# A change to a kernel

A Trainium2 kernel in raw Bass. Each change is traced through the code before it is run; then its result is given, and at the end why.

## The inputs

From the reference program:

~~~python
kernel_name = 'mk_xattn_seq_d2_seqx_r2_f949a3'
~~~

The reference program's inputs, by name, type and shape:

~~~text
x: float32 [8, 100, 640]
ctx_2048: float32 [8, 722, 1024]
fside_S_0: float32 [100]
L0_xattn_Wq: float32 [640, 640]
L0_xattn_Wk: float32 [640, 1024]
L0_xattn_Wv: float32 [640, 1024]
L0_xattn_Wk_ip: float32 [640, 1024]
L0_xattn_Wv_ip: float32 [640, 1024]
L0_xattn_Wo: float32 [640, 640]
L0_xattn_bo: float32 [640]
L1_xattn_Wq: float32 [640, 640]
L1_xattn_Wk: float32 [1024, 640]
L1_xattn_Wv: float32 [1024, 640]
L1_xattn_Wk_ip: float32 [1024, 640]
L1_xattn_Wv_ip: float32 [1024, 640]
L1_xattn_Wout: float32 [640, 640]
L1_xattn_bout: float32 [640]
~~~

## The kernel

This version passes the check below. Parts that the changes do not touch are left out, as marked.

~~~python
from contextlib import ExitStack
import concourse.bass as bass
import numpy as np
from concourse import mybir
ALU = mybir.AluOpType
ACT = mybir.ActivationFunctionType
AX = mybir.AxisListType
F32 = mybir.dt.float32
F32R = mybir.dt.float32r
F16 = mybir.dt.float16
BF16 = mybir.dt.bfloat16
I32 = mybir.dt.int32
P = 128
B, S, C, CC = 8, 100, 640, 1024
TOK = 722
H, D = 20, 32
TEXT = 77
IP = TOK - TEXT
LAYERS = 2
HG = P // D
G = H // HG
KT = CC // P
CT = C // P
NT = 6
ODD = IP - (NT - 1) * P
ODDS = B * ODD
TW = ODDS + B * TEXT
TT = 5
IPO = 96
KW = IPO + IP
SW = KW + 1
N0, N1 = 323, 322
MAXW = IPO + N0
ROWSTEP = 512 - IPO
Q4 = HG * S
QPW = G * Q4 + 32
QHW = G * S + 32
VS = 2 * D + 2
PW = Q4 + 32
MT = B * S // 2
STEPS = B * G
QK = KT // 4
QW = QK * C
CB = 10400
ORDER = (0, 2, 1, 3)
SC = float(D) ** -0.5
SEM = 0.5
TINY = 1e-30
VSC = 2.0 ** -25
TOP = 2.0 ** 14
TOPQ = 2.0 ** 2
SHIFT = 2.0 ** 12
EXP_BITS = 0x7F800000
LOWEST = -3.0e38
POOL_LOW = (1, 3, 5)
def ip_cols(j):
    return (0, P) if j == 0 else (IPO + ODD + (j - 1) * P, IPO + ODD + j * P)
def xattn_pair_kernel(nc, ctx_d, text_d, x_d, w_d, wq_d, wo_d, bias_d, mask_d, const_d, sel_d, kd, qd, vd, cd, out_d):
    with ExitStack() as stack:
        def sb(name, shape, dt):
            return stack.enter_context(nc.sbuf_tensor(name, shape, dt))
        def psum(name, shape, dt=F32):
            return stack.enter_context(nc.psum_tensor(name, shape, dt))
        def sem(name):
            return stack.enter_context(nc.semaphore(name))
        w_hl = sb("w_hl", [P, 2, 2, KT, C], F16)
        cbuf = sb("cbuf", [P, 2, CB], F16)
        raw = sb("raw", [P, KT * TW], F32)
        t_hl = sb("t_hl", [P, 2, KT, TW], F16)
        qo = sb("qo", [P, CT, B * S], F32)
        extra = sb("extra", [P, CT * MT], F32)
        def c_part(b, m):
            return cbuf[:, b, m * KT * IP:(m + 1) * KT * IP].rearrange("p (k t) -> p k t", k=KT)
        ctx_raw = raw[:, 0:KT * IP].rearrange("p (k t) -> p k t", k=KT)
        text_raw = raw[:, :].rearrange("p (k t) -> p k t", k=KT)
        slots = [cbuf[:, 1, 2 * n * QW:2 * (n + 1) * QW].bitcast(F32) for n in range(4)]
        wq = cbuf[:, 0, 0:2 * CT * C].bitcast(F32).rearrange("p (k n) -> p k n", k=CT)
        x_late = cbuf[:, 0, 2 * CT * C:2 * CT * (C + MT)].bitcast(F32).rearrange("p (c t) -> p c t", c=CT)
        x_first = extra[:, :].rearrange("p (c t) -> p c t", c=CT)
        wo = (raw[:, 0:CT * C].rearrange("p (k n) -> p k n", k=CT), wq)
        x_raw = raw[:, CT * C:CT * (C + MT)].rearrange("p (c t) -> p c t", c=CT)
        xq = ((x_first, x_late), (x_first, x_raw))
        sizes = [2 * (NT + 1) * HG * VS // 2, 3 * Q4, 2 * HG * D, IP + 1, C, NT * PW, QHW, HG * KW,
                 QPW, G * TEXT]
        ends = [int(e) for e in np.cumsum([0] + sizes)]
# ... lines 86 to 91 left out
        acc = acc[0:S].rearrange("s (b h d) -> s b h d", b=2, h=HG)
        khl = khl.bitcast(F16)[:, 0:2 * IP].rearrange("p (m t) -> p m t", m=2)
        p_hi, p_lo = (pp[:, m * NT * PW // 2:(m + 1) * NT * PW // 2].bitcast(F16).rearrange("p (t q) -> p t q", t=NT)
                      for m in range(2))
# ... lines 96 to 102 left out
        vt = [arena[:, text_w + 2 * kt_w + n * vt_w:text_w + 2 * kt_w + (n + 1) * vt_w].bitcast(F16)
              .rearrange("p (h v) -> p h v", v=VS) for n in range(2)]
        semq = [raw[0:S, n * IP:(n + 1) * IP] for n in range(2)]
        ti = raw[:, 2 * IP:3 * IP]
        sem_lo = [raw[0:S, 3 * IP + n * SW // 2:3 * IP + (n + 1) * SW // 2].bitcast(BF16) for n in range(2)]
        junk = raw[0:S, 3 * IP + SW:3 * IP + SW + (IP + 1) // 2].bitcast(BF16)[:, 0:IP]
        sem_hi = sb("sem_hi", [S, 2, SW], F32R)
        const = sb("const", [P, P], F32)
        ident = const[:, 0:P]
        ident16 = sb("ident16", [P, P], F16)
        ident_r = sb("ident_r", [S, S], F32R)
        bias = sb("bias", [P, LAYERS, CT], F32)
        mask = sb("mask", [S, LAYERS], F32)
        mx = sb("mx", [S, 2, HG], F32)
        mxh = sb("mxh", [S, P + 4 * HG], F16)
# ... lines 118 to 144 left out
        st = psum("st", [P, 2, 512])
        pv = psum("pv", [P, 2, 512])
        const_in, ready, sel_in = sem("const_in"), sem("ready"), sem("sel_in")
        x_in, wq_in, wo_in = (sem("x_in0"), sem("x_in1")), sem("wq_in"), sem("wo_in")
        text_in, t_parts, t_chain, t_high, t_scaled = (sem("text_in"), sem("t_parts"), sem("t_chain"), sem("t_high"),
                                                       sem("t_scaled"))
        t_low = (sem("t_low_even"), sem("t_low_odd"))
        w_in = [sem(f"w_in{n}") for n in range(4)]
        w_parts, w_chain, w_high, w_low = sem("w_parts"), sem("w_chain"), sem("w_high"), sem("w_low")
        ctx_in, ctx_parts, ctx_chain, ctx_high, ctx_scaled = (sem("ctx_in"), sem("ctx_parts"), sem("ctx_chain"),
                                                              sem("ctx_high"), sem("ctx_scaled"))
        ctx_low = (sem("ctx_low_even"), sem("ctx_low_odd"))
        c_out, c_load = (sem("c_out0"), sem("c_out1")), (sem("c_load0"), sem("c_load1"))
        bank_full, bank_free = (sem("bank_full0"), sem("bank_full1")), (sem("bank_free0"), sem("bank_free1"))
        kt_high, kt_low, kt_out = sem("kt_high"), sem("kt_low"), (sem("kt_out0"), sem("kt_out1"))
        vt_high, vt_low, vt_out = sem("vt_high"), sem("vt_low"), (sem("vt_out0"), sem("vt_out1"))
        tile_pads, odd_unit_ok, odd_at, odd_scaled, odd_placed = (sem("tile_pads"), sem("odd_unit_ok"), sem("odd_at"),
                                                                  sem("odd_scaled"), sem("odd_placed"))
        q_parts, q_chain, q_hi_ok, q_lo_ok, qw_out = (sem("q_parts"), sem("q_chain"), sem("q_hi_ok"), sem("q_lo_ok"),
                                                      sem("qw_out"))
        qp_in, kp_in, vt_in = ((sem(f"{n}0"), sem(f"{n}1")) for n in ("qp_in", "kp_in", "vt_in"))
        kthl_in = sem("kthl_in")
        row_full, row_free = sem("row_full"), sem("row_free")
        k_full, k_high, k_low, kw_out = sem("k_full"), sem("k_high"), sem("k_low"), sem("kw_out")
        v_full, v_high, v_low = sem("v_full"), sem("v_high"), sem("v_low")
        units_ok, scale_steps, row_scale, back_ok, zeroed, pads = (sem("units_ok"), sem("scale_steps"), sem("row_scale"),
                                                                   sem("back_ok"), sem("zeroed"), sem("pads"))
        probs, semq_ok, sem_ok, mxh_ok = sem("probs"), sem("semq_ok"), sem("sem_ok"), sem("mxh_ok")
        s_full, p_high, p_low = sem("s_full"), sem("p_high"), (sem("p_low_dve"), sem("p_low_pool"))
        pv_tile, pv_read, norm, o_sum = sem("pv_tile"), sem("pv_read"), sem("norm"), sem("o_sum")
        y_out = sem("y_out")
        def need(eng, s, n):
            if n > 0:
                eng.wait_ge(s, n)
        def split_done(eng, r):
            for s in ctx_low:
                eng.wait_ge(s, (r + 1) * KT // 2)
        def on_pool(j):
            return j in POOL_LOW
        def low_done(eng, u, j):
            if j < 0:
                u, j = u - 1, j + NT
            if u >= 0:
                mine = [t for t in range(NT) if on_pool(t) == on_pool(j)]
                eng.wait_ge(p_low[on_pool(j)], u * len(mine) + mine.index(j) + 1)
        first_use = []
        for l in range(LAYERS):
            first_use += [("out", l - 1, 0, c) for c in range(CT)] if l else []
            first_use += [("q", l, 0, c) for c in range(CT)]
# ... lines 194 to 197 left out
            first_use += [("vt", l, t, c) for t in range(TT) for c in range(2)] + [("odd", l, 0, c) for c in range(2)]
        first_use += [("out", LAYERS - 1, half, c) for half in range(2) for c in range(CT)]
        USE = {name: n for n, name in enumerate(first_use)}
        def bank_ready(eng, *name):
            n = USE[name]
            need(eng, bank_free[n % 2], n // 2)
            return banks[n % 2], bank_full[n % 2]
        def bank_filled(eng, *name):
            n = USE[name]
            eng.wait_ge(bank_full[n % 2], n // 2 + 1)
            return banks[n % 2], bank_free[n % 2]
        def bank_done(eng, *name):
            n = USE[name]
            eng.wait_ge(bank_free[n % 2], n // 2 + 1)
        row_names = []
        for l in range(LAYERS):
            row_names += [("oT", STEPS - 1)] if l else []
            row_names += [("w", l, 0)] + ([] if l else [("text",)]) + [("w", l, 1), ("w", l, 2)]
# ... lines 216 to 218 left out
            for i in range(B):
                for g in range(G):
# ... lines 221 to 226 left out
                    if u + 1 < (l + 1) * STEPS:
                        row_names += [("max", u + 1, h) for h in range(HG)] + [("shift", u + 1)]
        row_names.append(("oT", LAYERS * STEPS - 1))
        ROW = {name: n for n, name in enumerate(row_names)}
        def row_ready(eng, *name):
            need(eng, row_free, ROW[name])
        def row_filled(eng, *name):
            eng.wait_ge(row_full, ROW[name] + 1)
        def row_done(eng, *name):
            eng.wait_ge(row_free, ROW[name] + 1)
        def placed(n, each):
            return each * (n // 2 + 1)
        def q_rows(r):
            return qo[:, :, r % B * S:(r % B + 1) * S]
        def q_col(g, h):
            return (h * G + g) * S
        def exists(u, l):
            return u < (l + 1) * STEPS
        block = stack.enter_context(nc.Block())
        @block.sync
        def _(sp):
            def place_q(r):
                sp.wait_ge(q_lo_ok, r + 1)
                if r >= 2:
                    sp.wait_ge(qp_in[r % 2], placed(r - 2, 48))
                    sp.wait_ge(s_full, NT * G * (r - 1))
                sp.dma_start(qd[r % 2], qhl[:, :, 0:G * S]).then_inc(qw_out, 16)
# ... lines 254 to 257 left out
            def place_k(n):
                b, g = n // G % B, n % G
                sp.wait_ge(k_low, 2 * n + 2)
                sp.dma_start(kd[b, g, :, :, IPO:KW], khl).then_inc(kw_out, 16)
                sp.wait_ge(kw_out, 16 * (n + 1))
                need(sp, s_full, NT * (n - 1))
                for m, part in enumerate((0, 0, 1)):
                    sp.dma_start(kp[m * D:(m + 1) * D, n % 2],
                                 kd[b, g, :, part].rearrange("(h d) t -> d h t", h=HG)).then_inc(kp_in[n % 2], 16)
            def place_vt(n):
                b, g = n // G % B, n % G
                need(sp, pv_tile, NT * (n - 1))
                sp.dma_start(vst[0:TEXT, n % 2, 0], vd[b * TEXT:(b + 1) * TEXT, g * HG:(g + 1) * HG]
                             ).then_inc(vt_in[n % 2], 16)
            def place_odd(r):
                b = r % B
                need(sp, odd_scaled, r)
                sp.dma_start(odd_in[IPO:IPO + ODD, :], odd_v[b * ODD:(b + 1) * ODD, :]).then_inc(odd_at, 16)
            def place_kt(i):
                if i:
                    row_done(sp, "logit", i - 1)
                for m in range(2):
                    sp.dma_start(kthl[:, m], kd[i, :, :, m, 0:TEXT].rearrange("g p t -> p g t")).then_inc(kthl_in, 16)
            sp.dma_start(const[:], const_d).then_inc(const_in, 16)
            sp.dma_start(bias[:], bias_d).then_inc(const_in, 16)
            sp.dma_start(mask[:], mask_d).then_inc(const_in, 16)
            sp.dma_start(x_first, x_d[0]).then_inc(x_in[0], 16)
            sp.dma_start(wq, wq_d[0]).then_inc(wq_in, 16)
            sp.dma_start(raw[:], text_d).then_inc(text_in, 16)
            sp.dma_start(x_late, x_d[1]).then_inc(x_in[1], 16)
            for s in t_low:
                sp.wait_ge(s, KT // 2)
            sp.dma_start(raw[:, 0:KT * IP], ctx_d[0]).then_inc(ctx_in, 16)
            for l in range(LAYERS):
                for g in range(G):
                    sp.wait_ge(kt_low, 2 * (G * l + g) + 2)
                    for m in range(2):
                        sp.dma_start(kd[:, g, :, m, 0:IPO].rearrange("b p t -> p b t"),
                                     kt[g % 2][:, m]).then_inc(kt_out[g % 2], 16)
                for t in range(TT):
                    n = min(P, B * TEXT - t * P)
                    sp.wait_ge(vt_low, 2 * (TT * l + t) + 2)
# ... lines 300 to 321 left out
                        if i < B - 1:
                            if g == 1 and l:
                                place_kt(i + 1)
                            if g == 2:
                                place_q(r + 1)
                            if g == 3:
                                place_odd(r + 1)
                        if exists(u + 2, l):
                            place_k(u + 2)
            for half in range(2):
                for c in range(CT):
                    bank_done(sp, "out", 1, half, c)
                    sp.dma_start(out_d[half][:, c], xq[1][half][:, c, :]).then_inc(y_out, 16)
            sp.wait_ge(y_out, 16 * 2 * CT)
        @block.tensor
        def _(pe):
            def linear(weight, src, *name):
                _, _, half, c = name
                bank, full = bank_ready(pe, *name)
                for k in range(CT):
                    mm = nc.tensor.matmul(bank[:, 0:MT], weight[:, k, c * P:(c + 1) * P], src[:, k],
                                          start=(k == 0), stop=(k == CT - 1))
                mm.then_inc(full, 1)
            def q_tile(l, half, c):
                if c == 0:
                    pe.wait_ge(wq_in, 16 * (l + 1))
                    if l:
                        for t in range(CT):
                            bank_done(pe, "out", 0, half, t)
                    else:
                        pe.wait_ge(x_in[half], 16)
                linear(wq, xq[l][half], "q", l, half, c)
            def out_tile(l, half, c):
                if c == 0:
                    row_done(pe, "oT", (l + 1) * STEPS - 1 - (0 if half else STEPS // 2))
                    if half == 0:
                        pe.wait_ge(wo_in, 16 * (l + 1))
                        pe.wait_ge(v_low, 2 * (l + 1) * STEPS)
                linear(wo[l], qo[:, :, half * MT:(half + 1) * MT], "out", l, half, c)
            def pairs(out, x, w, ks=range(KT), each_k=None):
                for k in ks:
                    if each_k:
                        each_k(k)
                    for m, (a, b) in enumerate(((0, 0), (0, 1), (1, 0))):
                        mm = nc.tensor.matmul(out, x[a](k), w[b](k), start=(k == 0 and m == 0),
                                              stop=(k == KT - 1 and m == 2))
                return mm
            def text_weights(v, a, b):
                return [lambda k, m=m: tw[:, m, v, k, a:b] for m in range(2)]
            def ip_weights(v, a, b):
                return [lambda k, m=m: w_hl[:, m, v, k, a:b] for m in range(2)]
            def texts(a, b):
                return [lambda k, m=m: t_hl[:, m, k, a:b] for m in range(2)]
            def ips(r, a, b):
                return [lambda k, m=m: c_part(r % 2, m)[:, k, a:b] for m in range(2)]
            def turn(src, chain, n, *name):
                pe.wait_ge(chain, n)
                row_ready(pe, *name)
                nc.tensor.transpose(rows[:, 0, 0:P], src[:, 0:1].to_broadcast([P, P]), ident).then_inc(row_full, 1)
            def weight_turn(l, m):
                turn(ws, w_chain, 5 * (4 * l + m) + 1, "w", l, m)
# ... lines 383 to 393 left out
            def vt_unit(l, t):
                if t == 0:
                    pe.wait_ge(w_low, 16 * l + 8)
                for c in range(2):
                    bank, full = bank_ready(pe, "vt", l, t, c)
                    a = ODDS + t * P
                    b = min(a + P, TW)
                    pairs(bank[0:b - a, 0:C // 2], texts(a, b), text_weights(1, c * C // 2, (c + 1) * C // 2)
                          ).then_inc(full, 1)
            def odd_unit(l):
                pe.wait_ge(w_low, 16 * (l + 1))
                pe.wait_ge(k_low, 2 * l * STEPS + 2)
                for c in range(2):
                    bank, full = bank_ready(pe, "odd", l, 0, c)
                    pairs(bank[:, 0:C // 2], texts(0, P), ip_weights(1, c * C // 2, (c + 1) * C // 2)
                          ).then_inc(full, 1)
            def context_ready(r, k):
                if r < B:
                    pe.wait_ge(ctx_low[k % 2], r * (KT // 2) + k // 2 + 1)
                elif k == 0:
                    pe.wait_ge(c_load[r % 2], placed(r % B, 16))
            def k_part(n, c, half):
                r, g = n // G, n % G
                if half == 0:
                    need(pe, v_low, 2 * (n - 1) + c + 1 if n % STEPS else 0)
                a, w = (0, N0) if c == 0 else (N0, N1)
                ks = range(half * KT // 2, (half + 1) * KT // 2)
                each = (lambda k: context_ready(r, k)) if g == 0 and c == 0 else None
                mm = pairs(banks[c][:, 0:w], ip_weights(0, g * P, (g + 1) * P), ips(r, a, a + w), ks, each)
                if half:
                    mm.then_inc(k_full, 1)
            def v_tile(n, t):
# ... lines 426 to 431 left out
                if t >= 4:
                    mm.then_inc(v_full, 1)
            def max_scores(n, h):
                r, g = n // G, n % G
                if h == 0:
                    pe.wait_ge(kp_in[n % 2], placed(n, 48))
                    if g == 0:
                        pe.wait_ge(qp_in[r % 2], placed(r, 48))
                row_ready(pe, "max", n, h)
                q = qp[0:IPO, r % 2, q_col(g, h):q_col(g, h) + P]
# ... lines 442 to 444 left out
            def max_turn(n):
                pe.wait_ge(mxh_ok, 2 * n + 2)
                row_ready(pe, "shift", n)
                for h in range(HG):
                    mm = nc.tensor.transpose(rows_h[:, h * S:(h + 1) * S], mxh[:, 4 * h:4 * h + P], ident16[0:S, 0:S])
                mm.then_inc(row_full, 1)
# ... lines 451 to 470 left out
            def weigh(u, j):
                low_done(pe, u, j)
                if j == 0:
                    pe.wait_ge(v_low, 2 * u + 2)
                    pe.wait_ge(vt_in[u % 2], placed(u, 16))
                    pe.wait_ge(odd_placed, 2 * u + 2)
                    need(pe, pv_read, u)
# ... lines 478 to 484 left out
            def o_turn(u):
                pe.wait_ge(o_sum, u + 1)
                row_ready(pe, "oT", u)
                nc.tensor.transpose(rows[:, 0, 0:S], acc[:, 0].rearrange("s h d -> s (h d)"),
                                    ident[0:S, 0:S]).then_inc(row_full, 1)
# ... lines 490 to 499 left out
            def turn_probs(i):
                pe.wait_ge(probs, 5 * i + 5)
                row_ready(pe, "pT", i)
                nc.tensor.transpose(rows[:, 0, 0:S], pr[:], ident[0:S, 0:S]).then_inc(row_full, 1)
            def text_ip(i):
# ... lines 505 to 508 left out
                cut = 512 - IPO
                for c, at, (s, e) in ((0, IPO, (0, cut)), (1, 0, (cut, IP))):
                    mm = pairs(rows[0:b - a, c, at:at + e - s], texts(a, b), ips(B + i, s, e))
                mm.then_inc(row_full, 1)
            def semantic(i):
                row_done(pe, "pT", i)
                row_ready(pe, "semq", i)
                cut = 512 - IPO
                for c, at, (s, e) in ((0, IPO, (0, cut)), (1, 0, (cut, IP))):
                    mm = nc.tensor.matmul(rows[0:S, c, at:at + e - s], pT[:], ti[0:TEXT, s:e], start=True, stop=True)
                mm.then_inc(row_full, 1)
            def window(l, i, g):
# ... lines 521 to 531 left out
                if l == 0 and g == 1 and i < B - 1:
                    turn(cs, ctx_chain, 5 * (i + 1) + 1, "ctx", i + 1)
                if more:
                    v_tile(n, 2)
# ... lines 536 to 584 left out
            def first_step(l):
                u = l * STEPS
                for h in range(HG):
                    max_scores(u, h)
                max_turn(u)
# ... lines 590 to 602 left out
            vt_unit(0, 0)
            turn(cs, ctx_chain, 1, "ctx", 0)
            vt_unit(0, 1), vt_unit(0, 2)
            weight_turn(0, 3)
# ... lines 607 to 666 left out
                out_tile(1, 1, c)
        @block.scalar
        def _(act):
            def load_quarter(l, n):
                if l or n >= 4:
                    if n >= 4:
                        act.wait_ge(w_low, 16 * l + n - 3)
                    else:
                        act.wait_ge(v_full, 2 * STEPS)
                        act.wait_ge(c_out[1], 16 * B // 2)
                w, q = ORDER[n // 4], n % 4
                act.dma_start(slots[n % 4], w_d[l * 4 + w][:, q * QW:(q + 1) * QW]).then_inc(w_in[n % 4], 16)
            def split_weight(l, m):
                act.wait_ge(w_chain, 5 * (4 * l + m) + 5)
                for q in range(4):
                    a = q * QK
                    out = tw[:, 0, m] if m < 2 else w_hl[:, 0, m - 2]
                    nc.scalar.activation(out[:, a:a + QK, :].rearrange("p k c -> p (k c)"), slots[q], ACT.Copy,
                                         scale=wscale[:, ORDER[m]:ORDER[m] + 1]).then_inc(w_high, 1)
                    if q and m < 3:
                        load_quarter(l, 4 * m + 3 + q)
                if m < 3:
                    load_quarter(l, 4 * m + 7)
            def split_text(k):
                if k % 2:
                    act.wait_ge(t_scaled, k // 2 + 1)
                nc.scalar.activation(t_hl[:, 0, k, :], text_raw[:, k, :], ACT.Copy,
                                     scale=1.0 if k % 2 else ts[:, 4:5]).then_inc(t_high, 1)
            def split_context(r, k):
                if k % 2:
                    act.wait_ge(ctx_scaled, r * (KT // 2) + (k // 2 + 1))
                nc.scalar.activation(c_part(r % 2, 0)[:, k, :], ctx_raw[:, k, :], ACT.Copy,
                                     scale=1.0 if k % 2 else csb[:, r, 0:1]).then_inc(ctx_high, 1)
            def load_context(r):
                split_done(act, r - 1)
                act.dma_start(raw[:, 0:KT * IP], ctx_d[r]).then_inc(ctx_in, 16)
            def store_context(r):
                split_done(act, r)
                act.dma_start(cd[r], cbuf[:, r % 2, 0:2 * KT * IP]).then_inc(c_out[r % 2], 16)
            def fetch_context(i):
                act.wait_ge(c_out[i % 2], placed(i, 16))
                act.dma_start(cbuf[:, i % 2, 0:2 * KT * IP], cd[i]).then_inc(c_load[i % 2], 16)
            def q_tile(l, half, c):
                bank, free = bank_filled(act, "q", l, half, c)
                nc.scalar.activation(qo[:, c, half * MT:(half + 1) * MT], bank[:, 0:MT], ACT.Copy).then_inc(free, 1)
            def q_split(r):
                act.wait_ge(q_chain, 5 * (r // B) + 5)
                need(act, qw_out, 16 * r)
                if r > B:
                    row_done(act, "logit", r - B - 1)
                nc.scalar.activation(qhl[:, 0, 0:G * S].rearrange("p (g q) -> p g q", g=G), q_rows(r),
                                     ACT.Copy, scale=qs[:, 4:5]).then_inc(q_hi_ok, 1)
# ... lines 719 to 729 left out
            def vt_unit(l, t):
                n = min(P, B * TEXT - t * P)
                for c in range(2):
                    bank, _ = bank_filled(act, "vt", l, t, c)
                    if c == 0 and t >= 2:
                        act.wait_ge(vt_out[t % 2], 16 * (3 if t % 2 == 0 else 2) * l + 16 * (t // 2))
                    nc.scalar.activation(vt[t % 2][0:n, c * H // 2:(c + 1) * H // 2, 0:D],
                                         bank[0:n, 0:C // 2].rearrange("p (h d) -> p h d", d=D), ACT.Copy,
                                         scale=VSC).then_inc(vt_high, 1)
            def odd_unit(l):
                act.wait_ge(odd_unit_ok, l + 1)
                need(act, odd_at, 16 * l * B)
                for c in range(2):
                    bank, free = bank_filled(act, "odd", l, 0, c)
                    nc.scalar.activation(odd_v[:, c * C // 2:(c + 1) * C // 2], bank[0:ODDS, 0:C // 2], ACT.Copy,
                                         scale=oinv[0:ODDS, :]).then_inc(free, 1)
            def k_unit(n, c):
                act.wait_ge(k_full, 2 * n + (c + 1))
                if c == 0:
                    need(act, kw_out, 16 * n)
                a, w = (0, N0) if c == 0 else (N0, N1)
                nc.scalar.activation(khl[:, 0, a:a + w], banks[c][:, 0:w], ACT.Copy, scale=VSC).then_inc(k_high, 1)
            def v_unit(n, c):
                act.wait_ge(v_full, 2 * n + (c + 1))
                if c == 0:
                    need(act, pv_tile, NT * (n - 1))
# ... lines 756 to 761 left out
            def exps(u, j):
                r = u // G
                act.wait_ge(s_full, u * NT + (j + 1))
                low_done(act, u, j - 3)
                need(act, pv_tile, (u - 1) * NT + j + 1)
                if j == 0:
                    act.wait_ge(row_scale, r + 1)
                scale = rs[:, r % 2, 4:5] if j == 0 else rs[:, r % 2, 1:2]
                nc.scalar.activation(p_hi[:, j, 0:Q4], st[:, j % 2, 0:Q4], ACT.Exp, scale=scale)
                nc.scalar.activation(prob[:, j % 3, :], st[:, j % 2, 0:Q4], ACT.Exp, scale=scale).then_inc(p_high, 1)
            def o_turn(u):
                row_filled(act, "oT", u)
                i, g = u // G % B, u % G
                nc.scalar.activation(qo[:, g, i * S:(i + 1) * S], rows[:, 0, 0:S], ACT.Copy).then_inc(row_free, 1)
            def logits(i):
                r = B + i
                row_filled(act, "logit", i)
                act.wait_ge(probs, i * 5 + 2)
                nc.scalar.activation(pr[:, 0:TEXT], rows[0:S, 0, 0:TEXT], ACT.Exp, bias=sm[:, 1:2],
                                     scale=rs[0:S, r % 2, 0:1]).then_inc(row_free, 1)
            def semantic(i):
                act.wait_ge(semq_ok, i + 1)
                if i >= 2:
                    act.wait_ge(s_full, NT * G * (B + i - 1))
                nc.scalar.activation(sem_hi[:, i % 2, IPO:KW], semq[i % 2], ACT.Copy).then_inc(sem_ok, 1)
            def window(l, i, g):
# ... lines 788 to 791 left out
                def split():
                    for k in splits:
                        split_context(r + 1, k)
                        break
                if u % STEPS and more:
                    k_unit(n, 1)
                exps(u, 0)
                if l == 0 and i < B - 1 and g == 1:
                    act.wait_ge(ctx_chain, 5 * (r + 1) + 5)
                    if r >= 1:
                        act.wait_ge(c_out[(r + 1) % 2], placed(r - 1, 16))
                    else:
                        act.wait_ge(w_low, 16)
                split()
                exps(u, 1)
                if l == 0 and g == 3 and i < B - 1:
                    store_context(r + 1)
                    if i < B - 2:
                        load_context(r + 2)
                    else:
                        act.dma_start(wo[0], wo_d[0]).then_inc(wo_in, 16)
                        act.dma_start(x_raw, x_d[1]).then_inc(x_in[1], 16)
                if l == 0 and g == 0 and i == 1:
                    act.dma_start(x_first, x_d[0]).then_inc(x_in[0], 16)
                if l == 0 and g == 0 and i == B - 1:
                    act.wait_ge(c_out[0], 16 * B // 2)
                    act.dma_start(wq, wq_d[1]).then_inc(wq_in, 16)
                if l and g == 4 and i < B - 1:
                    act.wait_ge(v_full, 2 * (u + 1))
                    if i < B - 2:
                        fetch_context(i + 2)
                    else:
                        act.dma_start(wo[1], wo_d[1]).then_inc(wo_in, 16)
                split()
                exps(u, 2)
                if l and i < B - 1 and g == 2:
                    logits(i + 1)
                exps(u, 3)
                if u % STEPS:
                    o_turn(u - 1)
                if more:
                    v_unit(n, 0)
# ... lines 834 to 857 left out
            q_tile(0, 1, 0), q_tile(0, 1, 1)
            q_tile(0, 1, 2), q_tile(0, 1, 3), q_tile(0, 1, 4)
            split_weight(0, 2)
            vt_unit(0, 0)
            act.wait_ge(ctx_chain, 5)
            for k in range(KT):
                split_context(0, k)
            vt_unit(0, 1), vt_unit(0, 2), vt_unit(0, 3)
            split_weight(0, 3)
            store_context(0)
            load_context(1)
            vt_unit(0, 4)
            for c in range(2):
                bank_done(act, "vt", 0, TT - 1, c)
            q_split(0)
            act.wait_ge(kt_out[0], 96)
            act.wait_ge(vt_out[0], 48)
            k_unit(0, 0), k_unit(0, 1)
            odd_unit(0)
            act.wait_ge(pads, 1)
# ... lines 878 to 893 left out
            for c in range(CT):
                q_tile(1, 1, c)
            fetch_context(0)
            split_weight(1, 2)
            kt_unit(1, 0), kt_unit(1, 1), kt_unit(1, 2)
            split_weight(1, 3)
            act.wait_ge(w_low, 32)
            fetch_context(1)
            kt_unit(1, 3), kt_unit(1, 4)
            for t in range(TT):
# ... lines 904 to 921 left out
        def _(pool):
            def clear_tiles(l):
                for n in range(2):
                    nc.gpsimd.memset(kt[n].rearrange("p m b t -> p (m b t)"), 0.0)
                for n in range(2):
                    last = nc.gpsimd.memset(vt[n].rearrange("p h v -> p (h v)"), 1.0)
                last.then_inc(tile_pads, 1)
# ... lines 929 to 943 left out
            def scale_text(k):
                nc.gpsimd.tensor_tensor(text_raw[:, k, :], text_raw[:, k, :], ts[:, 4:5].to_broadcast([P, TW]),
                                        ALU.mult).then_inc(t_scaled, 1)
            def split_text(k):
                pool.wait_ge(t_high, k + 1)
                nc.gpsimd.tensor_tensor(t_hl[:, 1, k, :], text_raw[:, k, :], t_hl[:, 0, k, :],
                                        ALU.subtract).then_inc(t_low[1], 1)
            def scale_context(r, k):
                if k == 1:
                    pool.wait_ge(ctx_chain, r * 5 + 5)
                nc.gpsimd.tensor_tensor(ctx_raw[:, k, :], ctx_raw[:, k, :], csb[:, r, 0:1].to_broadcast([P, IP]),
                                        ALU.mult).then_inc(ctx_scaled, 1)
            def split_context(r, k):
                pool.wait_ge(ctx_high, r * KT + (k + 1))
                nc.gpsimd.tensor_tensor(c_part(r % 2, 1)[:, k, :], ctx_raw[:, k, :], c_part(r % 2, 0)[:, k, :],
                                        ALU.subtract).then_inc(ctx_low[1], 1)
            def scale_odd(r):
                pool.wait_ge(odd_at, 16 * (r + 1))
                pool.wait_ge(row_scale, r + 1)
                nc.gpsimd.tensor_tensor(odd_sc, odd_in[:], rs[:, r % 2, 6:7].to_broadcast([P, C]),
                                        ALU.mult).then_inc(odd_scaled, 1)
# ... lines 965 to 973 left out
            def prob_low(u, j):
                pool.wait_ge(p_high, u * NT + j + 1)
                nc.gpsimd.tensor_tensor(p_lo[:, j, 0:Q4], prob[:, j % 3, :], p_hi[:, j, 0:Q4],
                                        ALU.subtract).then_inc(p_low[1], 1)
# ... lines 978 to 1014 left out
            for k in range(1, KT, 2):
                split_context(0, k)
            for l in range(LAYERS):
                if l:
                    row_filled(pool, "oT", STEPS - 1)
# ... lines 1020 to 1033 left out
        def _(dve):
            def turned_max(ap, *name):
                row_filled(dve, *name)
                nc.vector.tensor_reduce(ap[:, 1:2], rows[:, 0, 0:P], AX.X, ALU.max).then_inc(row_free, 1)
                row_done(dve, *name)
# ... lines 1039 to 1047 left out
            def weight_part(l, n):
                dve.wait_ge(w_in[n % 4], 16 * (4 * l + n // 4 + 1))
                nc.vector.tensor_reduce(wparts[:, n // 4 % 2, n % 4:n % 4 + 1], slots[n % 4], AX.X, ALU.max,
                                        apply_absolute_value=True).then_inc(w_parts, 1)
            def weight_max(l, m):
                dve.wait_ge(w_parts, 16 * l + 4 * m + 4)
                if l or m:
                    dve.wait_ge(w_chain, 5 * (4 * l + m))
                nc.vector.tensor_reduce(ws[:, 0:1], wparts[:, m % 2], AX.X, ALU.max).then_inc(w_chain, 1)
            def weight_scale(l, m):
                w = ORDER[m]
                turned_max(ws, "w", l, m)
                scale_chain(ws, w_chain, 5 * (4 * l + m), wscale[:, w:w + 1], winv[:, w:w + 1])
            def weight_low(l, n):
                m, a = n // 4, n % 4 * QK
                w = ORDER[m]
                dve.wait_ge(w_high, 16 * l + n + 1)
                dst = [tw[:, p, m] if m < 2 else w_hl[:, p, m - 2] for p in range(2)]
                nc.vector.scalar_tensor_tensor(dst[1][:, a:a + QK, :].rearrange("p k c -> p (k c)"), slots[n % 4],
                                               wscale[:, w:w + 1], dst[0][:, a:a + QK, :].rearrange("p k c -> p (k c)"),
                                               ALU.mult, ALU.subtract).then_inc(w_low, 1)
            def weight_parts(l, m, qs):
                for q in qs:
                    weight_part(l, 4 * m + q)
            def weight_lows(l, m, qs):
                for q in qs:
                    weight_low(l, 4 * m + q)
            def text_part(k):
                dve.wait_ge(text_in, 16)
                nc.vector.tensor_reduce(cparts[:, k:k + 1], text_raw[:, k, :], AX.X, ALU.max,
                                        apply_absolute_value=True).then_inc(t_parts, 1)
            def text_low(k):
                dve.wait_ge(t_high, k + 1)
                nc.vector.scalar_tensor_tensor(t_hl[:, 1, k, :], text_raw[:, k, :], ts[:, 4:5], t_hl[:, 0, k, :],
                                               ALU.mult, ALU.subtract).then_inc(t_low[0], 1)
            def context_part(r, k):
                dve.wait_ge(ctx_in, r * 16 + 16)
                nc.vector.tensor_reduce(cparts[:, k:k + 1], ctx_raw[:, k, :], AX.X, ALU.max,
                                        apply_absolute_value=True).then_inc(ctx_parts, 1)
            def context_max(r):
                dve.wait_ge(ctx_parts, r * KT + KT)
                nc.vector.tensor_reduce(cs[:, 0:1], cparts[:], AX.X, ALU.max).then_inc(ctx_chain, 1)
            def context_scale(r):
                turned_max(cs, "ctx", r)
                scale_chain(cs, ctx_chain, 5 * r, csb[:, r, 0:1], csb[:, r, 1:2])
            def context_low(r, k):
                dve.wait_ge(ctx_high, r * KT + (k + 1))
                nc.vector.scalar_tensor_tensor(c_part(r % 2, 1)[:, k, :], ctx_raw[:, k, :], csb[:, r, 0:1],
                                               c_part(r % 2, 0)[:, k, :], ALU.mult, ALU.subtract).then_inc(ctx_low[0], 1)
# ... lines 1097 to 1107 left out
            def vt_unit(l, t):
                n = min(P, B * TEXT - t * P)
                for c in range(2):
                    dve.wait_ge(vt_high, 2 * (TT * l + t) + c + 1)
                    bank, free = bank_filled(dve, "vt", l, t, c)
                    hi, lo = (vt[t % 2][0:n, c * H // 2:(c + 1) * H // 2, m * D:(m + 1) * D] for m in range(2))
                    nc.vector.scalar_tensor_tensor(lo, bank[0:n, 0:C // 2].rearrange("p (h d) -> p h d", d=D), VSC, hi,
                                                   ALU.mult, ALU.subtract).then_inc(free, 1)
                    bank_done(dve, "vt", l, t, c)
                    nc.vector.memset(sm[:, 3:4], 0.0).then_inc(vt_low, 1)
            def out_tile(l, half, c):
                bank, free = bank_filled(dve, "out", l, half, c)
                x = xq[1][half]
                if l == 0:
                    dve.wait_ge(x_in[half], 32)
                nc.vector.scalar_tensor_tensor(x[:, c, :], bank[:, 0:MT], bias[:, l, c:c + 1], x[:, c, :],
                                               ALU.add, ALU.add).then_inc(free, 1)
            def q_part(l, half, c):
                bank_done(dve, "q", l, half, c)
                n = CT * half + c
                nc.vector.tensor_reduce(qparts[:, n:n + 1], qo[:, c, half * MT:(half + 1) * MT], AX.X, ALU.max,
                                        apply_absolute_value=True).then_inc(q_parts, 1)
            def q_max(l):
                dve.wait_ge(q_parts, 2 * CT * (l + 1))
                nc.vector.tensor_reduce(qs[:, 0:1], qparts[:], AX.X, ALU.max).then_inc(q_chain, 1)
            def q_scale(l):
                turned_max(qs, "q", l)
                scale_chain(qs, q_chain, 5 * l, qs[:, 4:5], qs[:, 5:6], TOPQ)
            def q_split(r):
                dve.wait_ge(q_hi_ok, r + 1)
                nc.vector.scalar_tensor_tensor(qhl[:, 1, 0:G * S].rearrange("p (g q) -> p g q", g=G), q_rows(r),
                                               qs[:, 4:5], qhl[:, 0, 0:G * S].rearrange("p (g q) -> p g q", g=G),
                                               ALU.mult, ALU.subtract).then_inc(q_lo_ok, 1)
            def layer_scale(l):
                dve.wait_ge(w_chain, 20 * (l + 1))
                dve.wait_ge(q_chain, 5 * (l + 1))
                nc.vector.tensor_scalar(wrow[:, 0:2], winv[:, 0:2], qs[:, 5:6], SC / VSC, ALU.mult,
                                        ALU.mult).then_inc(units_ok, 1)
                nc.vector.tensor_copy(wrow[:, 2:4], winv[:, 2:4]).then_inc(units_ok, 1)
                nc.vector.tensor_scalar(oinv[:], winv[:, 3:4], ts[:, 5:6], None, ALU.mult).then_inc(odd_unit_ok, 1)
            def new_scale(r):
                l, b, to = r // B, r % B, rs[:, r % 2]
                dve.wait_ge(ctx_chain, 5 * (min(r, B - 1) + 1))
                dve.wait_ge(units_ok, 2 * l + 2)
                if r >= 2:
# ... lines 1153 to 1169 left out
            def k_unit(n, c):
                dve.wait_ge(k_high, 2 * n + (c + 1))
                a, w = (0, N0) if c == 0 else (N0, N1)
                nc.vector.scalar_tensor_tensor(khl[:, 1, a:a + w], banks[c][:, 0:w], VSC, khl[:, 0, a:a + w],
                                               ALU.mult, ALU.subtract).then_inc(k_low, 1)
# ... lines 1175 to 1198 left out
            def shift_parts(n):
                row_done(dve, "max", n, HG - 1)
                nc.vector.tensor_scalar(mx_hi, mx[:], 1.0 / SHIFT, None, ALU.mult).then_inc(mxh_ok, 1)
                dve.wait_ge(mxh_ok, 2 * n + 1)
                nc.vector.scalar_tensor_tensor(mx_lo, mx_hi, -SHIFT, mx[:], ALU.mult, ALU.add).then_inc(mxh_ok, 1)
            def shift_put(n):
                r, g = n // G, n % G
                row_filled(dve, "shift", n)
                out = qp[IPO:P, r % 2, 0:G * Q4].rearrange("p (h q) -> p h q", h=HG)[:, :, g * S:(g + 1) * S]
                nc.vector.tensor_copy(out, rows_h[IPO:P, 0:Q4].rearrange("p (h q) -> p h q", h=HG)).then_inc(row_free, 1)
            def prob_low(u, j):
                dve.wait_ge(p_high, u * NT + (j + 1))
                nc.vector.tensor_tensor(p_lo[:, j, 0:Q4], prob[:, j % 3, :], p_hi[:, j, 0:Q4],
                                        ALU.subtract).then_inc(p_low[0], 1)
# ... lines 1213 to 1232 left out
            def logits(i):
                r, base = B + i, 5 * i
                row_filled(dve, "logit", i)
                dve.wait_ge(row_scale, r + 1)
                nc.vector.tensor_reduce(sm[:, 0:1], rows[0:S, 0, 0:TEXT], AX.X, ALU.max).then_inc(probs, 1)
                dve.wait_ge(probs, base + 1)
                nc.vector.tensor_scalar(sm[:, 1:2], sm[:, 0:1], rs[0:S, r % 2, 0:1], -1.0, ALU.mult,
                                        ALU.mult).then_inc(probs, 1)
            def text_probs(i):
                base = 5 * i
                row_done(dve, "logit", i)
                nc.vector.tensor_reduce(sm[:, 2:3], pr[:, 0:TEXT], AX.X, ALU.add).then_inc(probs, 1)
                dve.wait_ge(probs, base + 3)
                nc.vector.reciprocal(sm[:, 2:3], sm[:, 2:3]).then_inc(probs, 1)
                dve.wait_ge(probs, base + 4)
                nc.vector.tensor_scalar(pr[:, 0:TEXT], pr[:, 0:TEXT], sm[:, 2:3], None, ALU.mult).then_inc(probs, 1)
            def probs_put(i):
                row_filled(dve, "pT", i)
                nc.vector.tensor_copy(pT[:], rows[0:TEXT, 0, 0:S]).then_inc(row_free, 1)
            def text_ip(i):
                row_filled(dve, "ti", i)
                nc.vector.tensor_scalar(ti[0:TEXT, :], rows_f[0:TEXT, IPO:KW], csb[0:TEXT, i, 1:2], ts[0:TEXT, 5:6],
                                        ALU.mult, ALU.mult).then_inc(row_free, 1)
            def semantic(i):
                r = B + i
                row_filled(dve, "semq", i)
                nc.vector.tensor_scalar(semq[i % 2], rows_f[0:S, IPO:KW], rs[0:S, r % 2, 5:6], None,
                                        ALU.mult).then_inc(row_free, 1)
                row_done(dve, "semq", i)
                nc.vector.memset(sm[:, 3:4], 0.0).then_inc(semq_ok, 1)
            def semantic_low(i):
                dve.wait_ge(sem_ok, 2 * i + 1)
                nc.vector.tensor_tensor(sem_lo[i % 2][:, IPO:KW], semq[i % 2], sem_hi[:, i % 2, IPO:KW],
                                        ALU.subtract).then_inc(sem_ok, 1)
# ... lines 1267 to 1277 left out
                def context_work(count):
                    for _, c in zip(range(count), parts):
                        context_part(i + 1 + (g == G - 1), c)
                def low():
                    for c in lows:
                        context_low(i + 1, c)
                        break
# ... lines 1285 to 1342 left out
            def first_step(l):
                for h in range(HG):
                    maxima(l * STEPS, h)
                shift_parts(l * STEPS)
# ... lines 1347 to 1458 left out
def kernel(x, ctx_2048, fside_S_0, L0_xattn_Wq, L0_xattn_Wk, L0_xattn_Wv, L0_xattn_Wk_ip, L0_xattn_Wv_ip,
# ... lines 1460 to 1463 left out
    def rows_first(w):
        w = np.asarray(w)
        return w.reshape(-1, P, w.shape[1]).transpose(1, 0, 2).reshape(P, -1)
# ... lines 1467 to 1476 left out
    arrays = {
        "ctx": ip.reshape(B, P, KT * IP),
        "text": np.concatenate([odd, text], axis=2).reshape(P, KT * TW),
        "x": xs,
        "w": np.stack([rows_first(w) for w in weights]),
        "wq": np.stack([rows_first(np.asarray(L0_xattn_Wq).T), rows_first(L1_xattn_Wq)]).reshape(LAYERS, P, CT, C),
        "wo": np.stack([rows_first(np.asarray(L0_xattn_Wo).T), rows_first(L1_xattn_Wout)]).reshape(LAYERS, P, CT, C),
        "bias": np.stack([np.asarray(b).reshape(CT, P).T for b in (L0_xattn_bo, L1_xattn_bout)], axis=1),
        "mask": np.stack([np.ones(S, np.float32), np.asarray(fside_S_0)], axis=1),
# ... lines 1486 to 1490 left out
    ins = [nc.dram_tensor(n, a.shape, mybir.dt.from_np(a.dtype), kind="ExternalInput").ap() for n, a in arrays.items()]
    kd = nc.dram_tensor("k_dram", (B, G, P, 2, KW), F16, kind="Internal").ap()
    qd = nc.dram_tensor("q_dram", (2, P, 2, G * S), F16, kind="Internal").ap()
    vd = nc.dram_tensor("v_dram", (B * TEXT, H, VS), F16, kind="Internal").ap()
    cd = nc.dram_tensor("c_dram", (B, P, 2 * KT * IP), F16, kind="Internal").ap()
    out = nc.dram_tensor("out_dram", (2, P, CT, MT), F32, kind="ExternalOutput").ap()
    xattn_pair_kernel(nc, *ins, kd, qd, vd, cd, out)
    got = run_bass_kernel_spmd(nc, [arrays], core_ids=[0]).results[0]["out_dram"]
    return got.transpose(0, 3, 2, 1).reshape(B, S, C)
~~~

## The check

Each version is built for the chip and then run in the instruction-level simulator with its race detector on. The run must end, and the outputs must be finite and agree with the reference within bounds. A version can fail by a data race, a semaphore race, a deadlock, NaN or inf, wrong values, a read of memory that it has not written, or a refusal by the build. The simulator fills memory that was never written with NaN and refuses most reads of bytes that still belong to an earlier tile.

## Change 1, to the kernel above

~~~diff
--- before.py
+++ after.py
@@ -41,6 +41,7 @@
 STEPS = B * G
 QK = KT // 4
 QW = QK * C
+CH = KT * IP // 2
 CB = 10400
 ORDER = (0, 2, 1, 3)
 SC = float(D) ** -0.5
@@ -278,6 +279,43 @@
                     row_done(sp, "logit", i - 1)
                 for m in range(2):
                     sp.dma_start(kthl[:, m], kd[i, :, :, m, 0:TEXT].rearrange("g p t -> p g t")).then_inc(kthl_in, 16)
+            def load_half(r, h):
+                if r:
+                    split_done(sp, r - 1)
+                sp.dma_start(raw[:, h * CH:(h + 1) * CH], ctx_d[r][:, h * CH:(h + 1) * CH]).then_inc(ctx_in, 16)
+            def store_half(r, m):
+                split_done(sp, r)
+                a, b = 2 * m * CH, 2 * (m + 1) * CH
+                sp.dma_start(cd[r][:, a:b], cbuf[:, r % 2, a:b]).then_inc(c_out[r % 2], 16)
+            def fetch_half(i, m):
+                a, b = 2 * m * CH, 2 * (m + 1) * CH
+                sp.wait_ge(c_out[i % 2], placed(i, 32))
+                sp.wait_ge(v_full, 2 * (LAYERS - 1) * STEPS + 2 * G * (i - 1))
+                sp.dma_start(cbuf[:, i % 2, a:b], cd[i][:, a:b]).then_inc(c_load[i % 2], 16)
+            def bulk(l, i, g):
+                if l == 0:
+                    if g < 2:
+                        store_half(i, g)
+                    if g >= 3 and i < B - 2:
+                        load_half(i + 2, g - 3)
+                    if g == 2 and i == 1:
+                        sp.dma_start(x_first, x_d[0]).then_inc(x_in[0], 16)
+                    if g == 3 and i == B - 2:
+                        split_done(sp, B - 1)
+                        sp.dma_start(wo[0], wo_d[0]).then_inc(wo_in, 16)
+                    if g == 4 and i == B - 2:
+                        sp.dma_start(x_raw, x_d[1]).then_inc(x_in[1], 16)
+                    if g == 2 and i == B - 1:
+                        sp.wait_ge(c_out[0], 32 * B // 2)
+                        sp.dma_start(wq, wq_d[1]).then_inc(wq_in, 16)
+                else:
+                    if g == 4 and i < B - 2:
+                        fetch_half(i + 2, 0)
+                    if g == 0 and 0 < i < B - 1:
+                        fetch_half(i + 1, 1)
+                    if g == 4 and i == B - 2:
+                        sp.wait_ge(v_full, 2 * (LAYERS * STEPS - G))
+                        sp.dma_start(wo[1], wo_d[1]).then_inc(wo_in, 16)
             sp.dma_start(const[:], const_d).then_inc(const_in, 16)
             sp.dma_start(bias[:], bias_d).then_inc(const_in, 16)
             sp.dma_start(mask[:], mask_d).then_inc(const_in, 16)
@@ -287,7 +325,8 @@
             sp.dma_start(x_late, x_d[1]).then_inc(x_in[1], 16)
             for s in t_low:
                 sp.wait_ge(s, KT // 2)
-            sp.dma_start(raw[:, 0:KT * IP], ctx_d[0]).then_inc(ctx_in, 16)
+            for h in range(2):
+                load_half(0, h)
             for l in range(LAYERS):
                 for g in range(G):
                     sp.wait_ge(kt_low, 2 * (G * l + g) + 2)
@@ -328,6 +367,7 @@
                                 place_odd(r + 1)
                         if exists(u + 2, l):
                             place_k(u + 2)
+                        bulk(l, i, g)
             for half in range(2):
                 for c in range(CT):
                     bank_done(sp, "out", 1, half, c)
@@ -411,7 +451,7 @@
                 if r < B:
                     pe.wait_ge(ctx_low[k % 2], r * (KT // 2) + k // 2 + 1)
                 elif k == 0:
-                    pe.wait_ge(c_load[r % 2], placed(r % B, 16))
+                    pe.wait_ge(c_load[r % 2], placed(r % B, 32))
             def k_part(n, c, half):
                 r, g = n // G, n % G
                 if half == 0:
@@ -673,7 +713,7 @@
                         act.wait_ge(w_low, 16 * l + n - 3)
                     else:
                         act.wait_ge(v_full, 2 * STEPS)
-                        act.wait_ge(c_out[1], 16 * B // 2)
+                        act.wait_ge(c_out[1], 32 * B // 2)
                 w, q = ORDER[n // 4], n % 4
                 act.dma_start(slots[n % 4], w_d[l * 4 + w][:, q * QW:(q + 1) * QW]).then_inc(w_in[n % 4], 16)
             def split_weight(l, m):
@@ -697,15 +737,9 @@
                     act.wait_ge(ctx_scaled, r * (KT // 2) + (k // 2 + 1))
                 nc.scalar.activation(c_part(r % 2, 0)[:, k, :], ctx_raw[:, k, :], ACT.Copy,
                                      scale=1.0 if k % 2 else csb[:, r, 0:1]).then_inc(ctx_high, 1)
-            def load_context(r):
-                split_done(act, r - 1)
-                act.dma_start(raw[:, 0:KT * IP], ctx_d[r]).then_inc(ctx_in, 16)
-            def store_context(r):
-                split_done(act, r)
-                act.dma_start(cd[r], cbuf[:, r % 2, 0:2 * KT * IP]).then_inc(c_out[r % 2], 16)
             def fetch_context(i):
-                act.wait_ge(c_out[i % 2], placed(i, 16))
-                act.dma_start(cbuf[:, i % 2, 0:2 * KT * IP], cd[i]).then_inc(c_load[i % 2], 16)
+                act.wait_ge(c_out[i % 2], placed(i, 32))
+                act.dma_start(cbuf[:, i % 2, 0:2 * KT * IP], cd[i]).then_inc(c_load[i % 2], 32)
             def q_tile(l, half, c):
                 bank, free = bank_filled(act, "q", l, half, c)
                 nc.scalar.activation(qo[:, c, half * MT:(half + 1) * MT], bank[:, 0:MT], ACT.Copy).then_inc(free, 1)
@@ -799,29 +833,11 @@
                 if l == 0 and i < B - 1 and g == 1:
                     act.wait_ge(ctx_chain, 5 * (r + 1) + 5)
                     if r >= 1:
-                        act.wait_ge(c_out[(r + 1) % 2], placed(r - 1, 16))
+                        act.wait_ge(c_out[(r + 1) % 2], placed(r - 1, 32))
                     else:
                         act.wait_ge(w_low, 16)
                 split()
                 exps(u, 1)
-                if l == 0 and g == 3 and i < B - 1:
-                    store_context(r + 1)
-                    if i < B - 2:
-                        load_context(r + 2)
-                    else:
-                        act.dma_start(wo[0], wo_d[0]).then_inc(wo_in, 16)
-                        act.dma_start(x_raw, x_d[1]).then_inc(x_in[1], 16)
-                if l == 0 and g == 0 and i == 1:
-                    act.dma_start(x_first, x_d[0]).then_inc(x_in[0], 16)
-                if l == 0 and g == 0 and i == B - 1:
-                    act.wait_ge(c_out[0], 16 * B // 2)
-                    act.dma_start(wq, wq_d[1]).then_inc(wq_in, 16)
-                if l and g == 4 and i < B - 1:
-                    act.wait_ge(v_full, 2 * (u + 1))
-                    if i < B - 2:
-                        fetch_context(i + 2)
-                    else:
-                        act.dma_start(wo[1], wo_d[1]).then_inc(wo_in, 16)
                 split()
                 exps(u, 2)
                 if l and i < B - 1 and g == 2:
@@ -864,8 +880,9 @@
                 split_context(0, k)
             vt_unit(0, 1), vt_unit(0, 2), vt_unit(0, 3)
             split_weight(0, 3)
-            store_context(0)
-            load_context(1)
+            for h in range(2):
+                split_done(act, 0)
+                act.dma_start(raw[:, h * CH:(h + 1) * CH], ctx_d[1][:, h * CH:(h + 1) * CH]).then_inc(ctx_in, 16)
             vt_unit(0, 4)
             for c in range(2):
                 bank_done(act, "vt", 0, TT - 1, c)
@@ -1081,7 +1098,7 @@
                 nc.vector.scalar_tensor_tensor(t_hl[:, 1, k, :], text_raw[:, k, :], ts[:, 4:5], t_hl[:, 0, k, :],
                                                ALU.mult, ALU.subtract).then_inc(t_low[0], 1)
             def context_part(r, k):
-                dve.wait_ge(ctx_in, r * 16 + 16)
+                dve.wait_ge(ctx_in, r * 32 + (k // 4 + 1) * 16)
                 nc.vector.tensor_reduce(cparts[:, k:k + 1], ctx_raw[:, k, :], AX.X, ALU.max,
                                         apply_absolute_value=True).then_inc(ctx_parts, 1)
             def context_max(r):
~~~

### Trace

1. The hunks, in order.
 - `CH = KT * IP // 2` = 8·645/2 = 2580.
 - New sync-side helpers `load_half`, `store_half`, `fetch_half` and `bulk` touch `raw`, `cbuf`, `cd`, `ctx_in`, `c_out`, `c_load`, `x_in`, `wo_in`, `wq_in`.
 - The first context load becomes two DMAs.
 - `bulk(l, i, g)` ends each window of the sync loop.
 - `context_ready` waits in units of 32.
 - `load_quarter` waits for `c_out[1]` at 32·4 = 128.
 - The scalar helpers for load and store go, and `fetch_context` increments by 32.
 - The scalar window loses its DMAs and `c_out` is counted by 32.
 - The prelude loads context 1 in halves, and its store 0 moves away.
 - `context_part` waits `r * 32 + (k // 4 + 1) * 16`.

2. Slices. A context is 8·645 = 5160 fp32 per partition, so the halves are columns 0:2580 and 2580:5160, which are chunks k = 0..3 and 4..7. `k // 4` picks the matching half. In `store_half`, a = 2·m·2580 gives 0:5160 and 5160:10320, which are `c_part(b, 0)` and `c_part(b, 1)`; `CB` is 10400. Shapes agree on both sides of every DMA.

3. Does every store still precede reuse of its buffer? Layer 0 window i issues `store_half(i, 0)` at g = 0 and `store_half(i, 1)` at g = 1, each after `split_done`. The scalar engine, before splitting context r+1, waits `c_out[(r + 1) % 2]` at `placed(r - 1, 32)`. For r = 1 that is 32, both halves of context 0; for r = 6 it is 32·(5//2+1) = 96, contexts 1, 3 and 5. The total is always complete, and context r+1 cannot be stored before it is split, so no later store can help meet the wait. These counts are sound.

4. Could the moved stores and loads block the sync queue in a cycle? `load_half(i + 2, 0)` at g = 3 waits for context i+1 to be split. The old code had the scalar engine demand the same `split_done` at g = 3, so the splits precede it, and their wait on `c_out` of i−1 is for stores issued a window earlier. `wq` at i = 7, g = 2 needs `c_out[0]` at 128; context 6 was stored at i = 6, g = 0 and 1. The layer 1 `load_quarter` needs `c_out[1]` at 128, met by context 7 at i = 7, g = 0 and 1. No cycle appears in the printed lines; `window` and `place_q` are partly left out.

5. Layer 1 fetches. `fetch_half(i + 2, 0)` at g = 4 waits `v_full` at 2·40 + 10·(i + 1); for i = 0 that is 90. The old wait was 2·(u + 1) with u = 40 + 4, also 90. The second half goes at g = 0 of the next window, for targets 2..7, with the same bound. `context_ready` for r = 10 waits `c_load[0]` at 64: 32 from `fetch_context(0)` plus 16 + 16. Only whole contexts are waited for, and a context's fetch follows use of the one two before it. The `wo[1]` wait is 2·(80 − 5) = 150, equal to the old 2·(u + 1) at i = 6. The unseen part of `text_ip` is not judged.

6. Is a completion increment of 32 legal in `fetch_context`? The Trainium skill's DMA page gives the handling of a completion increment that is a larger multiple of 16: the sequencer adds the excess. The overview says increments are by 16, which leaves a small doubt about the builder, but the consumer waits for the full 32.

7. The waits removed from the scalar queue. `wo[0]` overwrites `raw` at i = 6, g = 3 after `split_done(sp, B - 1)`, and `x_raw` follows it on the same queue at g = 4, after that same wait. `x_first` at i = 1, g = 2 follows sync waits on `q_lo_ok`, which rest on the layer 0 q tiles having been read. These close.

8. Now `ctx_in`. The start issues, with no wait between them because r = 0 skips `split_done`:
 `load_half(0, 0)`: `raw[:, 0:2580]`, +16 on `ctx_in`;
 `load_half(0, 1)`: `raw[:, 2580:5160]`, +16 on the same `ctx_in`.
 The reader of chunks 0..3 does `dve.wait_ge(ctx_in, 16)`, and of chunks 4..7 waits for 32. Which increments make the 16? Both DMAs are in flight on one semaphore.

9. Does the sync queue's order close that? The DMA page of the Trainium skill says completion is not FIFO per issuing engine, each of up to 16 DMA engines posts its own +1, and two in-flight DMAs sharing a semaphore can let a wait for the first pass on early completions of the second. With 128 partitions k = 16, so for example ten +1s from half 0 and six from half 1 reach 16 while some partitions of chunks 0..3 are still stale, unless an earlier wait of DVE already covers both halves. Nothing else in `context_part(0, k)` for k < 4 waits for half 0. The wait at 32 is safe, since it is the total then issued.

10. Do later trips do the same? For r = 1 the scalar prelude issues two halves back to back; both `split_done(act, 0)` waits are already met at the second, so nothing separates them. The reader waits 32 + 16 = 48 for k < 4, which can be met by a mix. For r = 2 the halves go at g = 3 and g = 4 of window 0; `split_done(1)` is the same value for both, and no wait on `ctx_in` is between, so 80 is ambiguous unless another wait of the sync queue separates them. For r = 7, 224 + 16 = 240, with the same condition. In the old code each context had one increment of 16, and the next load followed `split_done`, so each value had one meaning.

11. Comparison with the other paired transfers: `kp_in` in 48s, `c_out` and `c_load` in 32s wait for full sets. Only `ctx_in` is waited on at an intermediate value with two transfers outstanding.

12. Weighing. Slices, counts, and queue order hold in the printed lines. The one fault met is the half-way wait on `ctx_in`. It is a wait that increments from either DMA can meet, so the race detector should name a semaphore race; the same gap could alternatively be reported as a data race on `raw`. A simulator that completes same-queue transfers in order would give right values, but the detector does not depend on that outcome. Forecast: semaphore race at `context_part`.

Verdict before the run: it fails with a semaphore race (chance of passing: 14 in 100).

### Result

The version failed with a semaphore race.

~~~text
SemaphoreRace: DVE (I-32468) waits for semaphore $122 ctx_in >= 48, which can be met by Activation (I-27208) (incremented it to 48) and also by Activation (I-27211) (incremented it to 64): on hardware the wait may pass after either.
~~~

## Trying a fix

Step 10 found it for r = 1: 32 + 16 = 48 is DVE's `ctx_in >= 48`, and the Activation increments to 48 and 64 are the prelude's two unseparated halves. Step 8 asks the same at r = 0. Each half needs its own semaphore, for every context.

~~~diff
--- before.py
+++ after.py
@@ -153,5 +153,6 @@
         w_in = [sem(f"w_in{n}") for n in range(4)]
         w_parts, w_chain, w_high, w_low = sem("w_parts"), sem("w_chain"), sem("w_high"), sem("w_low")
-        ctx_in, ctx_parts, ctx_chain, ctx_high, ctx_scaled = (sem("ctx_in"), sem("ctx_parts"), sem("ctx_chain"),
+        ctx_in = (sem("ctx_in0"), sem("ctx_in1"))
+        ctx_parts, ctx_chain, ctx_high, ctx_scaled = (sem("ctx_parts"), sem("ctx_chain"),
                                                               sem("ctx_high"), sem("ctx_scaled"))
         ctx_low = (sem("ctx_low_even"), sem("ctx_low_odd"))
@@ -283,5 +284,5 @@
                 if r:
                     split_done(sp, r - 1)
-                sp.dma_start(raw[:, h * CH:(h + 1) * CH], ctx_d[r][:, h * CH:(h + 1) * CH]).then_inc(ctx_in, 16)
+                sp.dma_start(raw[:, h * CH:(h + 1) * CH], ctx_d[r][:, h * CH:(h + 1) * CH]).then_inc(ctx_in[h], 16)
             def store_half(r, m):
                 split_done(sp, r)
@@ -883,5 +884,5 @@
             for h in range(2):
                 split_done(act, 0)
-                act.dma_start(raw[:, h * CH:(h + 1) * CH], ctx_d[1][:, h * CH:(h + 1) * CH]).then_inc(ctx_in, 16)
+                act.dma_start(raw[:, h * CH:(h + 1) * CH], ctx_d[1][:, h * CH:(h + 1) * CH]).then_inc(ctx_in[h], 16)
             vt_unit(0, 4)
             for c in range(2):
@@ -1099,5 +1100,5 @@
                                                ALU.mult, ALU.subtract).then_inc(t_low[0], 1)
             def context_part(r, k):
-                dve.wait_ge(ctx_in, r * 32 + (k // 4 + 1) * 16)
+                dve.wait_ge(ctx_in[k // 4], r * 16 + 16)
                 nc.vector.tensor_reduce(cparts[:, k:k + 1], ctx_raw[:, k, :], AX.X, ALU.max,
                                         apply_absolute_value=True).then_inc(ctx_parts, 1)
~~~

Each semaphore now gains 16 per context, and its next load follows `split_done`, hence DVE's earlier waits on it, so `r * 16 + 16` has one meaning. One semaphore more is used. A left-out use of `ctx_in` would break the build, though the change needed none. The first race may have hidden a deadlock: `bulk` loads after `place_k(u + 2)`, while the left-out DVE window order may want a half sooner. A pass is more likely than not. Chance of passing: 77 in 100.

The patched version passed the check.

The run confirms that the whole patched version passes the check; it was not run on a chip. The patch cures the fault at every printed `ctx_in` increment and wait, adds no order between the halves and gives up no part of the change, at the cost of one semaphore. Separate semaphores are one cure and not the only one, as the try's "Each half needs its own semaphore" suggests. The deadlock risk in the forecast was a guess at left-out DVE lines, and none showed. No run tested the context 0 or later loads alone.

## Why change 1 failed

The deciding rule comes from the Trainium skill's DMA page: with two transfers in flight on one semaphore, a count below their total does not show which one has landed.

Before the change each context had one increment of 16, and the next load followed `split_done`, so each value of `ctx_in` had one meaning.

On a chip, early increments of the second half could fill the count while part of the first is stale (not run).

The trace in hindsight. Step 10 reached the reported pair, and steps 8 and 9 supplied the mechanism. Recounted, these hold: 5160 and 2580 in step 2, 32 and 96 in step 3, 128 in step 4, and 90, 64 and 150 in step 5.

Step 8 placed the fault first at r = 0. The message names only the r = 1 pair.

Step 6's doubt over the increment of 32 in `fetch_context` is settled for the check, since the patched version keeps it. Step 4 rested partly on left-out lines of `window` and `place_q`; the pass shows no deadlock in the check.

To carry over. When several DMAs share a completion semaphore, such as the parts of a split transfer, check each wait below the total of those that can be in flight together: such a value does not say which of them landed.
